# A change to a kernel

A Trainium2 kernel in raw Bass for eight cores. Each change is traced through the code before it is run; then its result is given, and at the end why.

## The inputs

From the reference program:

~~~python
kernel_name = 'mk_conv_preact_d1_conv_nchw128_79d41f'
_drawn_inputs = setup_inputs
def setup_inputs(seed: int = 0):
    np.random.seed(seed)
    _w = jnp.asarray
    def _rec_inputs():
        import jax
        import jax.numpy as jnp
        _gk = jax.random.key(seed)
        x = -8.268e-05 + 0.9999 * jax.random.normal(jax.random.fold_in(_gk, 1), (8, 128, 224, 224), jnp.float32)
        return x
    x = _rec_inputs()
    def _L0_conv_setup():
        import jax, jax.numpy as jnp
        import numpy as np
        WS = 7
        NUM_HEADS = 4
        key = jax.random.key(seed)
        k1, k2, k3 = jax.random.split(key, 3)
        B, C, H, W = (8, 128, 224, 224)
        x = jax.random.normal(k1, (B, C, H, W), dtype=jnp.float32)
        w_qkv = jax.random.normal(k2, (3 * C, C), dtype=jnp.float32) * C ** (-0.5)
        w_proj = jax.random.normal(k3, (C, C), dtype=jnp.float32) * C ** (-0.5)
        return {'x': x, 'w_qkv': w_qkv, 'w_proj': w_proj}
    _L0_conv_all = _L0_conv_setup()
    _L0_conv_in = {k: v for k, v in _L0_conv_all.items() if k in ('w_qkv', 'w_proj', )}
    del _L0_conv_all
    return {
        "x": x,
        "L0_conv_w_qkv": _L0_conv_in["w_qkv"],
        "L0_conv_w_proj": _L0_conv_in["w_proj"],
    }
def setup_inputs(seed=0):
    import zlib
    import numpy as np
    out = dict(_drawn_inputs(seed))
    spreads = {}
    factors = {}
    for name, (base, spread) in spreads.items():
        noise = np.random.default_rng([zlib.crc32(name.encode()), seed]).standard_normal(out[name].shape)
        drawn = base * np.exp(spread * noise) if base else spread * noise
        out[name] = jnp.asarray(drawn.astype(out[name].dtype))
    for name, factor in factors.items():
        out[name] = (out[name] * factor).astype(out[name].dtype)
    return out
~~~

## The kernel

This version passes the check below.

~~~python
import concourse.bass as bass
from concourse import mybir
from contextlib import ExitStack
FP32 = mybir.dt.float32
FP32R = mybir.dt.float32r
ALU = mybir.AluOpType
ACT = mybir.ActivationFunctionType
AX = mybir.AxisListType
WS = 7
N = WS * WS
NH = 4
GROUPS = 32
EPS = 1e-5
def window_attention_groupnorm_kernel(nc, x, w_qkv_t, w_proj_t, group_mean, out):
    P, PIXELS = x.shape
    C = P
    HD = C // NH
    SCALE = HD ** -0.5
    OCT = 8
    TOK = OCT * N
    UNIT = 2 * OCT
    UTOK = UNIT * N
    NUNIT = PIXELS // UTOK
    PAIRS = UNIT // 2
    PN = PAIRS * N
    HALF = P // 2
    UPS = 2
    STRIP = UPS * UTOK
    STRIPS = PIXELS // STRIP
    SLOTS = STRIPS // 2
    PIECES = STRIP // TOK
    COUNTS = PIXELS // TOK
    SLACK = HALF - N + 1
    BANK = 512
    RING = 2
    EXPS = 4
    assert NUNIT * UTOK == PIXELS and STRIPS * STRIP == PIXELS and STRIPS == 2 * SLOTS
    WARM_COUNT, WARM_MEAN, WARM_COEF = 24, 10, 4
    DEV, SPREAD, GROUP_STEPS = 1, 2, 4
    COEF_STEPS = 2
    ctx = ExitStack()
    with ctx:
        def sb(name, shape, dtype=FP32):
            return ctx.enter_context(nc.sbuf_tensor(name, shape, dtype))
        def pb(name, shape):
            return ctx.enter_context(nc.psum_tensor(name, shape, FP32))
        def sem(name):
            return ctx.enter_context(nc.semaphore(name))
        w_qkv = sb("w_qkv", [P, 3 * C])
        w_proj = sb("w_proj", [P, C])
        w_high = sb("w_high", [P, 2, C], FP32R)
        w_low = sb("w_low", [P, 2, C], FP32R)
        bias = sb("bias", [P, 2])
        group = sb("group", [P, P])
        bn = sb("bn", [P, COUNTS, 6])
        mv = sb("mv", [P, 2])
        minus_mean = sb("minus_mean", [P, 1])
        dev = sb("dev", [P, 1])
        spread = sb("spread", [P, 1])
        gvar = sb("gvar", [P, 1])
        minus_half = sb("minus_half", [P, 1])
        coef = sb("coef", [P, 2])
        pixels = sb("pixels", [P, SLOTS, STRIP])
        xn = sb("xn", [P, 2, UNIT, HALF])
        xn_high = sb("xn_high", [P, 2, UTOK], FP32R)
        xn_low = sb("xn_low", [P, 2, UTOK], FP32R)
        keys = sb("keys", [P, 2, UTOK + SLACK])
        queries = sb("queries", [P, 2, UTOK])
        values = sb("values", [P, RING, PAIRS, C])
        expd = sb("expd", [P, EXPS, NH, PN])
        att = sb("att", [P, RING, NH, PN])
        smax = sb("smax", [P, PN])
        half = sb("half", [P, 2, PN])
        den = sb("den", [P, 2, PN])
        rden = sb("rden", [P, 2, PN])
        att_out = sb("att_out", [P, 2, PAIRS, 2, N])
        ps_s = pb("ps_scores", [P, NH, BANK])
        ps_o = pb("ps_out", [P, 2, BANK])
        ps_even = pb("ps_even", [P, BANK])
        ps_odd = pb("ps_odd", [P, BANK])
        GCOL = BANK - 1
        s_w = sem("weights_loaded")
        s_pad = sem("pads_set")
        s_x = [sem(f"strip_loaded{i}") for i in range(SLOTS)]
        s_piece = [sem(f"last_counted_octet_loaded{i}") for i in range(PIECES)]
        s_st = [sem(f"strip_stored{i}") for i in range(SLOTS)]
        s_bn = sem("strip_counted")
        s_mv = sem("channel_stats_ready")
        s_gm = sem("group_mean_in_psum")
        s_c = sem("group_steps_done")
        s_gv = sem("group_var_in_psum")
        s_cp = sem("coef_steps_done")
        s_wh = sem("weights_high_ready")
        s_wl = sem("weights_low_ready")
        s_bias_ps = sem("bias_in_psum")
        s_bias = sem("bias_copied")
        s_xh = sem("unit_high_ready")
        s_k_ps = sem("octet_k_in_psum")
        s_q_ps = sem("octet_q_in_psum")
        s_v_ps = sem("octet_v_in_psum")
        s_s = sem("scores_in_psum")
        s_max = sem("max_ready")
        s_sub = sem("max_subtracted")
        s_e = sem("exp_ready")
        s_half = sem("half_sums_ready")
        s_den = sem("denominator_ready")
        s_r = sem("reciprocal_ready")
        s_o_ps = sem("attended_in_psum")
        s_p = sem("projected")
        s_low = sem("unit_low_ready")
        s_xn = sem("unit_normalised")
        s_even = sem("even_bank_copied")
        s_odd = sem("odd_bank_copied")
        s_free = sem("scores_used")
        s_att = sem("attention_ready")
        s_o = sem("attended_copied")
        s_res = sem("residual_added")
        def need(eng, semaphore, value):
            if value > 0:
                eng.wait_ge(semaphore, value)
        def plain(ap):
            return ap.bitcast(FP32)
        def octet_pixels(g):
            return pixels[:, g // PIECES % SLOTS, g % PIECES * TOK:(g % PIECES + 1) * TOK]
        def unit_pixels(u):
            return pixels[:, u // UPS % SLOTS, u % UPS * UTOK:(u % UPS + 1) * UTOK]
        def by_window(ap):
            return ap.rearrange("p (w n) -> p w n", n=N)
        def unit_tokens(u):
            return xn[:, u % 2, :, 0:N]
        counted = list(range(SLOTS, STRIPS)) + list(range(SLOTS))
        def loads_before(s):
            return (2 if s < SLOTS else 3) - (s % SLOTS == counted[-1])
        def steps(stages):
            offsets = [offset for _, offset in stages]
            for t in range(-max(offsets), NUNIT - min(offsets)):
                for stage, offset in stages:
                    if 0 <= t + offset < NUNIT:
                        stage(t + offset)
        block = ctx.enter_context(nc.Block())
        @block.sync
        def _(sp):
            def load(s):
                sp.dma_start(pixels[:, s % SLOTS, :],
                             x[:, s * STRIP:(s + 1) * STRIP]).then_inc(s_x[s % SLOTS], 16)
            for n, s in enumerate(counted[:-1]):
                need(sp, s_bn, n - SLOTS + 1)
                load(s)
                if n == 1:
                    sp.dma_start(w_qkv[:, :], w_qkv_t).then_inc(s_w, 16)
                    sp.dma_start(w_proj[:, :], w_proj_t).then_inc(s_w, 16)
                    sp.dma_start(group[:, :], group_mean).then_inc(s_w, 16)
            sp.wait_ge(s_bn, SLOTS)
            for o in range(PIECES):
                g = counted[-1] * PIECES + o
                sp.dma_start(octet_pixels(g), x[:, g * TOK:(g + 1) * TOK]).then_inc(s_piece[o], 16)
            for s in range(STRIPS - 1):
                sp.wait_ge(s_o_ps, (s + 1) * UPS + 1)
                sp.dma_start(out[:, s * STRIP:(s + 1) * STRIP],
                             pixels[:, s % SLOTS, :]).then_inc(s_st[s % SLOTS], 16)
                if 0 < s <= SLOTS:
                    sp.wait_ge(s_st[s - 1], 16)
                    load(s - 1 + SLOTS)
            for u in range(NUNIT - UPS, NUNIT):
                sp.wait_ge(s_o_ps, min(u + 2, NUNIT))
                if u == NUNIT - 1:
                    sp.wait_ge(s_res, 1)
                sp.dma_start(out[:, u * UTOK:(u + 1) * UTOK],
                             unit_pixels(u)).then_inc(s_st[SLOTS - 1], 16)
            for slot in range(SLOTS):
                sp.wait_ge(s_st[slot], 16 * (1 + (UPS if slot == SLOTS - 1 else 1)))
        @block.gpsimd
        def _(pool):
            pool.memset(xn[:, :, :, N:], 0.0).then_inc(s_pad, 1)
            pool.memset(keys[:, :, UTOK:], 0.0).then_inc(s_pad, 1)
            pool.memset(minus_half[:, :], -0.5).then_inc(s_pad, 1)
            pool.wait_ge(s_pad, 3)
            def low_part(u):
                pool.wait_ge(s_xh, u + 1)
                pool.tensor_tensor(xn_low[:, u % RING, :], unit_pixels(u), plain(xn_high[:, u % RING, :]),
                                   ALU.subtract).then_inc(s_low, 1)
            for u in range(RING):
                low_part(u)
            pool.wait_ge(s_c, GROUP_STEPS)
            pool.tensor_tensor(coef[:, 0:1], gvar[:, :], minus_half[:, :], ALU.pow).then_inc(s_cp, 1)
            pool.wait_ge(s_cp, 1)
            pool.tensor_tensor(coef[:, 1:2], minus_mean[:, :], coef[:, 0:1],
                               ALU.mult).then_inc(s_cp, 1)
            def sum_halves(u):
                a = expd[:, u % EXPS, :, :]
                pool.wait_ge(s_e, u + 1)
                need(pool, s_den, u)
                pool.tensor_tensor(half[:, :, :], a[:, 0:2, :], a[:, 2:4, :],
                                   ALU.add).then_inc(s_half, 1)
            def normalise_attention(u):
                pool.wait_ge(s_r, u + 1)
                need(pool, s_o_ps, u - RING + 1)
                pool.tensor_tensor(att[:, u % RING, :, :], expd[:, u % EXPS, :, :],
                                   rden[:, u % 2, :].unsqueeze(1).broadcast_to([P, NH, PN]),
                                   ALU.mult).then_inc(s_att, 1)
            def next_low_part(u):
                if u >= RING:
                    low_part(u)
            steps([(next_low_part, 3), (normalise_attention, -2), (sum_halves, 0)])
        @block.scalar
        def _(act):
            def loaded(u):
                s = u // UPS
                act.wait_ge(s_x[s % SLOTS], 16 * loads_before(s))
            def high_part(u):
                loaded(u)
                need(act, s_q_ps, 2 * (u - RING + 1))
                act.activation(xn_high[:, u % RING, :], unit_pixels(u), ACT.Copy).then_inc(s_xh, 1)
            for u in range(RING):
                high_part(u)
            act.wait_ge(s_w, 48)
            act.wait_ge(s_cp, 1)
            act.activation(w_high[:, :, :].rearrange("p a c -> p (a c)"), w_qkv[:, 0:2 * C],
                           ACT.Copy, scale=coef[:, 0:1]).then_inc(s_wh, 1)
            act.wait_ge(s_cp, COEF_STEPS)
            act.wait_ge(s_bias, 1)
            def next_high_part(u):
                if u >= RING:
                    high_part(u)
            def normalise(u):
                loaded(u)
                need(act, s_v_ps, 2 * (u - RING + 1))
                act.activation(unit_tokens(u), by_window(unit_pixels(u)), ACT.Identity,
                               scale=coef[:, 0:1], bias=coef[:, 1:2]).then_inc(s_xn, 1)
            def copy_q(u, o, ps, copied):
                act.wait_ge(s_q_ps, 2 * u + o + 1)
                need(act, s_s, u - RING + 1)
                act.activation(queries[:, u % RING, o * TOK:(o + 1) * TOK], ps[:, 0:TOK],
                               ACT.Identity, bias=bias[:, 0:1]).then_inc(copied, 1)
            def copy_k(u, o, ps, copied):
                act.wait_ge(s_k_ps, 2 * u + o + 1)
                need(act, s_s, u - RING + 1)
                act.activation(keys[:, u % RING, o * TOK:(o + 1) * TOK], ps[:, 0:TOK],
                               ACT.Identity, bias=bias[:, 1:2]).then_inc(copied, 1)
            def copy_v(u, o, ps, copied):
                act.wait_ge(s_v_ps, 2 * u + o + 1)
                need(act, s_o_ps, u - RING + 1)
                act.activation(values[:, u % RING, o * PAIRS // 2:(o + 1) * PAIRS // 2, :],
                               ps[:, :].rearrange("p (a c) -> p a c", c=C),
                               ACT.Copy).then_inc(copied, 1)
            def copy_first_k(u):
                copy_k(u, 0, ps_odd, s_odd)
            def copy_first_q(u):
                copy_q(u, 0, ps_even, s_even)
            def copy_second_q(u):
                copy_q(u, 1, ps_odd, s_odd)
            def copy_first_v(u):
                copy_v(u, 0, ps_even, s_even)
            def copy_second_v(u):
                copy_v(u, 1, ps_odd, s_odd)
            def copy_second_k(u):
                copy_k(u, 1, ps_even, s_even)
            def exp(u):
                a = expd[:, u % EXPS, :, :]
                act.wait_ge(s_sub, u + 1)
                act.activation(a, a, ACT.Exp, scale=-SCALE).then_inc(s_e, 1)
            def copy_attended(u):
                act.wait_ge(s_o_ps, u + 1)
                need(act, s_p, u - 1)
                act.activation(att_out[:, u % 2, :, :, :].rearrange("p a j n -> p j a n"),
                               ps_o[:, :, 0:PN].rearrange("p j (a n) -> p j a n", n=N),
                               ACT.Copy).then_inc(s_o, 1)
            steps([(copy_second_k, 0), (copy_second_v, -4), (exp, -2), (copy_attended, -5),
                   (copy_second_q, 0), (next_high_part, 2), (copy_first_v, -3), (copy_first_k, 1),
                   (copy_first_q, 1), (normalise, -2)])
        @block.tensor
        def _(pe):
            def keep_warm(matmuls):
                for _ in range(matmuls):
                    pe.matmul(ps_odd[:, 0:TOK], xn_high[:, 0, 0:C], xn_high[:, 0, 0:TOK],
                              start=True, stop=True)
            pe.wait_ge(s_xh, 1)
            pe.wait_ge(s_bn, STRIPS - 4)
            keep_warm(WARM_COUNT)
            pe.wait_ge(s_bn, STRIPS)
            keep_warm(WARM_MEAN)
            pe.wait_ge(s_w, 48)
            pe.wait_ge(s_mv, 1)
            pe.matmul(ps_o[:, 0, GCOL:GCOL + 1], group[:, :], mv[:, 0:1], start=True,
                      stop=True).then_inc(s_gm, 1)
            pe.wait_ge(s_c, SPREAD)
            pe.matmul(ps_o[:, 0, GCOL:GCOL + 1], group[:, :], spread[:, :], start=True,
                      stop=True).then_inc(s_gv, 1)
            pe.wait_ge(s_pad, 3)
            keep_warm(WARM_COEF)
            pe.wait_ge(s_cp, COEF_STEPS)
            for w in range(2):
                mm = pe.matmul(ps_o[:, 1, GCOL - w:GCOL - w + 1], w_qkv[:, w * C:(w + 1) * C],
                               coef[:, 1:2], start=True, stop=True)
            mm.then_inc(s_bias_ps, 1)
            pe.wait_ge(s_wl, 1)
            def three_passes(ps, w, u, o):
                high = xn_high[:, u % RING, o * TOK:(o + 1) * TOK]
                low = xn_low[:, u % RING, o * TOK:(o + 1) * TOK]
                pe.matmul(ps[:, 0:TOK], w_high[:, w, :], high, start=True, stop=False)
                pe.matmul(ps[:, 0:TOK], w_high[:, w, :], low, start=False, stop=False)
                return pe.matmul(ps[:, 0:TOK], w_low[:, w, :], high, start=False, stop=True)
            def project_v(u, o, ps):
                for a in range(PAIRS // 2):
                    w = o * OCT + 2 * a
                    mm = pe.matmul(ps[:, a * C:(a + 1) * C],
                                   xn[:, u % 2, w:w + 2, :].rearrange("p j n -> p (j n)"),
                                   w_qkv[:, 2 * C:3 * C], start=True, stop=True)
                return mm
            def first_k(u):
                pe.wait_ge(s_low, 1).then_inc(s_low, -1)
                if u > 0:
                    pe.wait_ge(s_odd, 1).then_inc(s_odd, -1)
                three_passes(ps_odd, 1, u, 0).then_inc(s_k_ps, 1)
            def first_q(u):
                if u > 0:
                    pe.wait_ge(s_even, 1).then_inc(s_even, -1)
                three_passes(ps_even, 0, u, 0).then_inc(s_q_ps, 1)
            def second_k(u):
                pe.wait_ge(s_even, 1).then_inc(s_even, -1)
                three_passes(ps_even, 1, u, 1).then_inc(s_k_ps, 1)
            def second_q(u):
                pe.wait_ge(s_odd, 1).then_inc(s_odd, -1)
                three_passes(ps_odd, 0, u, 1).then_inc(s_q_ps, 1)
            def first_v(u):
                pe.wait_ge(s_xn, 1).then_inc(s_xn, -1)
                pe.wait_ge(s_even, 1).then_inc(s_even, -1)
                project_v(u, 0, ps_even).then_inc(s_v_ps, 1)
            def second_v(u):
                pe.wait_ge(s_odd, 1).then_inc(s_odd, -1)
                project_v(u, 1, ps_odd).then_inc(s_v_ps, 1)
            def scores(u):
                if u > 0:
                    pe.wait_ge(s_free, 1).then_inc(s_free, -1)
                for a in range(PAIRS):
                    for j in range(2):
                        t = (2 * a + j) * N
                        for h in range(NH):
                            rows = slice(h * HD, (h + 1) * HD)
                            mm = pe.matmul(ps_s[j * HALF:(j + 1) * HALF, h, a * N:(a + 1) * N],
                                           keys[rows, u % RING, t:t + HALF],
                                           queries[rows, u % RING, t:t + N], start=True, stop=True)
                mm.then_inc(s_s, 1)
            def attend(u):
                if u == NUNIT - 1:
                    pe.wait_ge(s_even, 1).then_inc(s_even, -1)
                    pe.wait_ge(s_odd, 1).then_inc(s_odd, -1)
                pe.wait_ge(s_att, 1).then_inc(s_att, -1)
                if u > 0:
                    pe.wait_ge(s_res, 1).then_inc(s_res, -1)
                for a in range(PAIRS):
                    for j in range(2):
                        rows = slice(j * HALF, j * HALF + N)
                        for h in range(NH):
                            mm = pe.matmul(ps_o[h * HD:(h + 1) * HD, j, a * N:(a + 1) * N],
                                           values[rows, u % RING, a, h * HD:(h + 1) * HD],
                                           att[rows, u % RING, h, a * N:(a + 1) * N],
                                           start=True, stop=True)
                mm.then_inc(s_o_ps, 1)
            def project(u):
                pe.wait_ge(s_o, 1).then_inc(s_o, -1)
                tokens = att_out[:, u % RING, :, :, :].rearrange("p a j n -> p (a j n)")
                for o in range(2):
                    mm = pe.matmul(ps_o[:, o, 0:TOK], w_proj[:, :],
                                   tokens[:, o * TOK:(o + 1) * TOK], start=True, stop=True)
                mm.then_inc(s_p, 1)
            def step(t):
                for stage, offset in ((project, -5), (first_q, 1), (second_v, -3), (second_k, 1),
                                      (scores, 0), (attend, -4), (second_q, 1), (first_v, -2),
                                      (first_k, 2)):
                    if 0 <= t + offset < NUNIT:
                        stage(t + offset)
            FULL = 5
            TURNS = (NUNIT - 2 - FULL) // 2
            for t in range(-2, FULL):
                step(t)
            with pe.Fori(0, TURNS):
                step(FULL)
                step(FULL + 1)
            for t in range(FULL + 2 * TURNS, NUNIT + 5):
                step(t)
        @block.vector
        def _(dve):
            dve.wait_ge(s_pad, 3)
            for n, s in enumerate(counted):
                if n < STRIPS - 1:
                    dve.wait_ge(s_x[s % SLOTS], 16 * (n // SLOTS + 1))
                for o in range(PIECES):
                    if n == STRIPS - 1:
                        dve.wait_ge(s_piece[o], 16)
                    ins = dve.bn_stats(bn[:, n * PIECES + o, :], octet_pixels(s * PIECES + o))
                ins.then_inc(s_bn, 1)
            dve.wait_ge(s_bn, STRIPS)
            dve.bn_aggr(mv[:, :], bn[:, :, :].rearrange("p a t -> p (a t)")).then_inc(s_mv, 1)
            dve.wait_ge(s_mv, 1)
            dve.wait_ge(s_gm, 1)
            dve.tensor_tensor(dev[:, :], mv[:, 0:1], ps_o[:, 0, GCOL:GCOL + 1],
                              ALU.subtract).then_inc(s_c, 1)
            dve.wait_ge(s_c, DEV)
            dve.scalar_tensor_tensor(spread[:, :], dev[:, :], dev[:, :], mv[:, 1:2], ALU.mult,
                                     ALU.add).then_inc(s_c, 1)
            dve.tensor_tensor(minus_mean[:, :], dev[:, :], mv[:, 0:1], ALU.subtract).then_inc(s_c, 1)
            dve.wait_ge(s_gv, 1)
            dve.tensor_scalar(gvar[:, :], ps_o[:, 0, GCOL:GCOL + 1], EPS, None, ALU.add).then_inc(s_c, 1)
            dve.wait_ge(s_wh, 1)
            dve.scalar_tensor_tensor(w_low[:, :, :].rearrange("p a c -> p (a c)"), w_qkv[:, 0:2 * C],
                                     coef[:, 0:1], plain(w_high[:, :, :]).rearrange("p a c -> p (a c)"),
                                     ALU.mult, ALU.subtract).then_inc(s_wl, 1)
            dve.wait_ge(s_bias_ps, 1)
            dve.tensor_scalar(bias[:, 0:1], ps_o[:, 1, GCOL:GCOL + 1], 1.0, None, ALU.mult)
            dve.tensor_scalar(bias[:, 1:2], ps_o[:, 1, GCOL - 1:GCOL], 1.0, None,
                              ALU.mult).then_inc(s_bias, 1)
            def max_of_heads(u):
                dve.wait_ge(s_s, u + 1)
                need(dve, s_sub, u)
                dve.tensor_reduce(smax[:, :], ps_s[:, :, 0:PN].rearrange("p h n -> p n h"), AX.X,
                                  ALU.max).then_inc(s_max, 1)
            def subtract_max(u):
                dve.wait_ge(s_max, u + 1)
                need(dve, s_half, u - EXPS + 3)
                dve.tensor_tensor(expd[:, u % EXPS, :, :],
                                  smax[:, :].unsqueeze(1).broadcast_to([P, NH, PN]),
                                  ps_s[:, :, 0:PN], ALU.subtract).then_inc(s_sub, 1)
                if u < NUNIT - 1:
                    dve.wait_ge(s_sub, u + 1).then_inc(s_free, 1)
            def sum_heads(u):
                dve.wait_ge(s_half, u + 1)
                dve.tensor_tensor(den[:, u % 2, :], half[:, 0, :], half[:, 1, :],
                                  ALU.add).then_inc(s_den, 1)
            def reciprocal(u):
                dve.wait_ge(s_den, u + 1)
                dve.reciprocal(rden[:, u % 2, :], den[:, u % 2, :]).then_inc(s_r, 1)
            def add_residual(u):
                dve.wait_ge(s_p, u + 1)
                px = unit_pixels(u).rearrange("p (o t) -> p o t", o=2)
                dve.tensor_tensor(px, ps_o[:, :, 0:TOK], px, ALU.add).then_inc(s_res, 1)
            steps([(add_residual, -5), (reciprocal, -2), (max_of_heads, 0), (subtract_max, 0), (sum_heads, -1)])
def kernel(x, L0_conv_w_qkv, L0_conv_w_proj):
    import numpy as np
    import concourse.bacc as bacc
    from concourse.bass_utils import run_bass_kernel_spmd
    x = np.asarray(x)
    B, C, H, W = x.shape
    windows = x.reshape(B, C, H // WS, WS, W // WS, WS).transpose(0, 1, 2, 4, 3, 5)
    windows = np.ascontiguousarray(windows).reshape(B, C, H * W)
    size = C // GROUPS
    shared = {
        "w_qkv_t": np.ascontiguousarray(np.asarray(L0_conv_w_qkv).T),
        "w_proj_t": np.ascontiguousarray(np.asarray(L0_conv_w_proj).T),
        "group_mean": np.kron(np.eye(GROUPS, dtype=np.float32),
                              np.full((size, size), 1.0 / size, np.float32)),
    }
    maps = [{"x": windows[b], **shared} for b in range(B)]
    nc = bacc.Bacc("TRN2", target_bir_lowering=False, num_devices=B)
    args = [nc.dram_tensor(n, a.shape, FP32, kind="ExternalInput").ap() for n, a in maps[0].items()]
    out = nc.dram_tensor("out", windows.shape[1:], FP32, kind="ExternalOutput").ap()
    window_attention_groupnorm_kernel(nc, *args, out)
    r = run_bass_kernel_spmd(nc, maps, core_ids=list(range(B)))
    y = np.stack([r.results[b]["out"] for b in range(B)])
    y = y.reshape(B, C, H // WS, W // WS, WS, WS).transpose(0, 1, 2, 4, 3, 5)
    return np.ascontiguousarray(y).reshape(B, C, H, W)
~~~

## The check

Each version is built for the chip and then run in the instruction-level simulator with its race detector on. The run must end, and the outputs must be finite and agree with the reference within bounds. A version can fail by a data race, a semaphore race, a deadlock, NaN or inf, wrong values, a read of memory that it has not written, or a refusal by the build. The simulator fills memory that was never written with NaN and refuses most reads of bytes that still belong to an earlier tile.

## Change 1, to the kernel above

~~~diff
--- before.py
+++ after.py
@@ -34,10 +34,14 @@
     BANK = 512
     RING = 2
     EXPS = 4
+    VALS = 3
+    EVEN = OCT * (N + 1)
     assert NUNIT * UTOK == PIXELS and STRIPS * STRIP == PIXELS and STRIPS == 2 * SLOTS
-    WARM_COUNT, WARM_MEAN, WARM_COEF = 24, 10, 4
-    DEV, SPREAD, GROUP_STEPS = 1, 2, 4
-    COEF_STEPS = 2
+    EARLY = 26
+    EARLY_SHARE, LATE_SHARE = EARLY / STRIPS, (STRIPS - EARLY) / STRIPS
+    WARM_COUNT, WARM_MEAN, WARM_COEF = 10, 3, 2
+    EARLY_STEPS, LATE_STEPS = 2, 4
+    DEV, SPREAD, MINUS_MEAN, GROUP_STEPS = 3, 4, 5, 6
     ctx = ExitStack()
     with ctx:
         def sb(name, shape, dtype=FP32):
@@ -48,30 +52,36 @@
             return ctx.enter_context(nc.semaphore(name))
         w_qkv = sb("w_qkv", [P, 3 * C])
         w_proj = sb("w_proj", [P, C])
-        w_high = sb("w_high", [P, 2, C], FP32R)
-        w_low = sb("w_low", [P, 2, C], FP32R)
-        bias = sb("bias", [P, 2])
-        group = sb("group", [P, P])
-        bn = sb("bn", [P, COUNTS, 6])
+        w_high = sb("w_high", [P, 3, C], FP32R)
+        w_low = sb("w_low", [P, 3, C], FP32R)
+        mv_early = sb("mv_early", [P, 2])
+        mv_share = sb("mv_share", [P, 2])
+        mv_late = sb("mv_late", [P, 2])
         mv = sb("mv", [P, 2])
+        apart = sb("apart", [P, 1])
+        between = sb("between", [P, 1])
+        var = sb("var", [P, 1])
         minus_mean = sb("minus_mean", [P, 1])
         dev = sb("dev", [P, 1])
         spread = sb("spread", [P, 1])
         gvar = sb("gvar", [P, 1])
         minus_half = sb("minus_half", [P, 1])
-        coef = sb("coef", [P, 2])
+        coef = sb("coef", [P, 1])
         pixels = sb("pixels", [P, SLOTS, STRIP])
-        xn = sb("xn", [P, 2, UNIT, HALF])
-        xn_high = sb("xn_high", [P, 2, UTOK], FP32R)
-        xn_low = sb("xn_low", [P, 2, UTOK], FP32R)
+        xn_high = sb("xn_high", [P, RING, UNIT, HALF], FP32R)
+        xn_low = sb("xn_low", [P, RING, UNIT, HALF], FP32R)
+        centred = sb("centred", [P, UTOK])
         keys = sb("keys", [P, 2, UTOK + SLACK])
         queries = sb("queries", [P, 2, UTOK])
+        values_made = sb("values_made", [P, VALS, PAIRS, C])
         values = sb("values", [P, RING, PAIRS, C])
         expd = sb("expd", [P, EXPS, NH, PN])
+        bn = expd[:, EXPS - 1, 0:2, :].rearrange("p h n -> p (h n)")[:, 0:6 * COUNTS]
+        group = expd[:, EXPS - 1, 2, 0:P]
         att = sb("att", [P, RING, NH, PN])
         smax = sb("smax", [P, PN])
         half = sb("half", [P, 2, PN])
-        den = sb("den", [P, 2, PN])
+        den = sb("den", [P, PN])
         rden = sb("rden", [P, 2, PN])
         att_out = sb("att_out", [P, 2, PAIRS, 2, N])
         ps_s = pb("ps_scores", [P, NH, BANK])
@@ -85,15 +95,15 @@
         s_piece = [sem(f"last_counted_octet_loaded{i}") for i in range(PIECES)]
         s_st = [sem(f"strip_stored{i}") for i in range(SLOTS)]
         s_bn = sem("strip_counted")
+        s_early = sem("early_stats_steps_done")
         s_mv = sem("channel_stats_ready")
         s_gm = sem("group_mean_in_psum")
         s_c = sem("group_steps_done")
         s_gv = sem("group_var_in_psum")
-        s_cp = sem("coef_steps_done")
+        s_cp = sem("coef_ready")
         s_wh = sem("weights_high_ready")
         s_wl = sem("weights_low_ready")
-        s_bias_ps = sem("bias_in_psum")
-        s_bias = sem("bias_copied")
+        s_xc = sem("unit_centred")
         s_xh = sem("unit_high_ready")
         s_k_ps = sem("octet_k_in_psum")
         s_q_ps = sem("octet_q_in_psum")
@@ -107,8 +117,9 @@
         s_r = sem("reciprocal_ready")
         s_o_ps = sem("attended_in_psum")
         s_p = sem("projected")
+        s_val = sem("values_moved")
+        s_last_v = sem("last_values_copied")
         s_low = sem("unit_low_ready")
-        s_xn = sem("unit_normalised")
         s_even = sem("even_bank_copied")
         s_odd = sem("odd_bank_copied")
         s_free = sem("scores_used")
@@ -120,14 +131,14 @@
                 eng.wait_ge(semaphore, value)
         def plain(ap):
             return ap.bitcast(FP32)
+        def unit_part(split, u):
+            return split[:, u % RING, :, 0:N]
         def octet_pixels(g):
             return pixels[:, g // PIECES % SLOTS, g % PIECES * TOK:(g % PIECES + 1) * TOK]
         def unit_pixels(u):
             return pixels[:, u // UPS % SLOTS, u % UPS * UTOK:(u % UPS + 1) * UTOK]
         def by_window(ap):
             return ap.rearrange("p (w n) -> p w n", n=N)
-        def unit_tokens(u):
-            return xn[:, u % 2, :, 0:N]
         counted = list(range(SLOTS, STRIPS)) + list(range(SLOTS))
         def loads_before(s):
             return (2 if s < SLOTS else 3) - (s % SLOTS == counted[-1])
@@ -149,7 +160,7 @@
                 if n == 1:
                     sp.dma_start(w_qkv[:, :], w_qkv_t).then_inc(s_w, 16)
                     sp.dma_start(w_proj[:, :], w_proj_t).then_inc(s_w, 16)
-                    sp.dma_start(group[:, :], group_mean).then_inc(s_w, 16)
+                    sp.dma_start(group, group_mean).then_inc(s_w, 16)
             sp.wait_ge(s_bn, SLOTS)
             for o in range(PIECES):
                 g = counted[-1] * PIECES + o
@@ -171,21 +182,20 @@
                 sp.wait_ge(s_st[slot], 16 * (1 + (UPS if slot == SLOTS - 1 else 1)))
         @block.gpsimd
         def _(pool):
-            pool.memset(xn[:, :, :, N:], 0.0).then_inc(s_pad, 1)
+            pool.memset(plain(xn_high[:, :, :, N:]), 0.0).then_inc(s_pad, 1)
+            pool.memset(plain(xn_low[:, :, :, N:]), 0.0).then_inc(s_pad, 1)
             pool.memset(keys[:, :, UTOK:], 0.0).then_inc(s_pad, 1)
             pool.memset(minus_half[:, :], -0.5).then_inc(s_pad, 1)
-            pool.wait_ge(s_pad, 3)
+            pool.wait_ge(s_pad, 4)
+            pool.wait_ge(s_c, GROUP_STEPS)
+            pool.tensor_tensor(coef[:, :], gvar[:, :], minus_half[:, :], ALU.pow).then_inc(s_cp, 1)
             def low_part(u):
-                pool.wait_ge(s_xh, u + 1)
-                pool.tensor_tensor(xn_low[:, u % RING, :], unit_pixels(u), plain(xn_high[:, u % RING, :]),
-                                   ALU.subtract).then_inc(s_low, 1)
-            for u in range(RING):
-                low_part(u)
-            pool.wait_ge(s_c, GROUP_STEPS)
-            pool.tensor_tensor(coef[:, 0:1], gvar[:, :], minus_half[:, :], ALU.pow).then_inc(s_cp, 1)
-            pool.wait_ge(s_cp, 1)
-            pool.tensor_tensor(coef[:, 1:2], minus_mean[:, :], coef[:, 0:1],
-                               ALU.mult).then_inc(s_cp, 1)
+                if u > 0:
+                    pool.wait_ge(s_xc, u)
+                    pool.wait_ge(s_xh, u + 1)
+                    need(pool, s_val, 16 * (u - 3))
+                    pool.tensor_tensor(unit_part(xn_low, u), by_window(centred[:, :]),
+                                       plain(unit_part(xn_high, u)), ALU.subtract).then_inc(s_low, 1)
             def sum_halves(u):
                 a = expd[:, u % EXPS, :, :]
                 pool.wait_ge(s_e, u + 1)
@@ -195,13 +205,12 @@
             def normalise_attention(u):
                 pool.wait_ge(s_r, u + 1)
                 need(pool, s_o_ps, u - RING + 1)
+                if u >= NUNIT - 4:
+                    pool.wait_ge(s_val, 16 * (u + 1))
                 pool.tensor_tensor(att[:, u % RING, :, :], expd[:, u % EXPS, :, :],
                                    rden[:, u % 2, :].unsqueeze(1).broadcast_to([P, NH, PN]),
                                    ALU.mult).then_inc(s_att, 1)
-            def next_low_part(u):
-                if u >= RING:
-                    low_part(u)
-            steps([(next_low_part, 3), (normalise_attention, -2), (sum_halves, 0)])
+            steps([(low_part, 1), (sum_halves, -1), (normalise_attention, -2)])
         @block.scalar
         def _(act):
             def loaded(u):
@@ -209,52 +218,63 @@
                 act.wait_ge(s_x[s % SLOTS], 16 * loads_before(s))
             def high_part(u):
                 loaded(u)
-                need(act, s_q_ps, 2 * (u - RING + 1))
-                act.activation(xn_high[:, u % RING, :], unit_pixels(u), ACT.Copy).then_inc(s_xh, 1)
-            for u in range(RING):
-                high_part(u)
+                need(act, s_v_ps, 2 * (u - RING + 1))
+                act.activation(unit_part(xn_high, u), by_window(unit_pixels(u)), ACT.Identity,
+                               bias=minus_mean[:, :]).then_inc(s_xh, 1)
+            act.wait_ge(s_c, MINUS_MEAN)
+            high_part(0)
             act.wait_ge(s_w, 48)
             act.wait_ge(s_cp, 1)
-            act.activation(w_high[:, :, :].rearrange("p a c -> p (a c)"), w_qkv[:, 0:2 * C],
-                           ACT.Copy, scale=coef[:, 0:1]).then_inc(s_wh, 1)
-            act.wait_ge(s_cp, COEF_STEPS)
-            act.wait_ge(s_bias, 1)
+            act.activation(w_high[:, :, :].rearrange("p a c -> p (a c)"), w_qkv[:, :],
+                           ACT.Copy, scale=coef[:, :]).then_inc(s_wh, 1)
+            def centre(u):
+                if u > 0:
+                    loaded(u)
+                    if u > 1:
+                        act.wait_ge(s_k_ps, 2 * (u - 1) + 1)
+                    act.activation(centred[:, :], unit_pixels(u), ACT.Identity,
+                                   bias=minus_mean[:, :]).then_inc(s_xc, 1)
             def next_high_part(u):
-                if u >= RING:
+                if u > 0:
                     high_part(u)
-            def normalise(u):
-                loaded(u)
-                need(act, s_v_ps, 2 * (u - RING + 1))
-                act.activation(unit_tokens(u), by_window(unit_pixels(u)), ACT.Identity,
-                               scale=coef[:, 0:1], bias=coef[:, 1:2]).then_inc(s_xn, 1)
+            def projected(ps):
+                return ps[:, 0:EVEN].rearrange("p (w n) -> p w n", w=OCT)[:, :, 0:N]
             def copy_q(u, o, ps, copied):
                 act.wait_ge(s_q_ps, 2 * u + o + 1)
                 need(act, s_s, u - RING + 1)
-                act.activation(queries[:, u % RING, o * TOK:(o + 1) * TOK], ps[:, 0:TOK],
-                               ACT.Identity, bias=bias[:, 0:1]).then_inc(copied, 1)
+                act.activation(by_window(queries[:, u % RING, o * TOK:(o + 1) * TOK]), projected(ps),
+                               ACT.Copy).then_inc(copied, 1)
             def copy_k(u, o, ps, copied):
                 act.wait_ge(s_k_ps, 2 * u + o + 1)
                 need(act, s_s, u - RING + 1)
-                act.activation(keys[:, u % RING, o * TOK:(o + 1) * TOK], ps[:, 0:TOK],
-                               ACT.Identity, bias=bias[:, 1:2]).then_inc(copied, 1)
+                act.activation(by_window(keys[:, u % RING, o * TOK:(o + 1) * TOK]), projected(ps),
+                               ACT.Copy).then_inc(copied, 1)
             def copy_v(u, o, ps, copied):
                 act.wait_ge(s_v_ps, 2 * u + o + 1)
-                need(act, s_o_ps, u - RING + 1)
-                act.activation(values[:, u % RING, o * PAIRS // 2:(o + 1) * PAIRS // 2, :],
+                need(act, s_val, 16 * (u - VALS + 1))
+                act.activation(values_made[:, u % VALS, o * PAIRS // 2:(o + 1) * PAIRS // 2, :],
                                ps[:, :].rearrange("p (a c) -> p a c", c=C),
                                ACT.Copy).then_inc(copied, 1)
             def copy_first_k(u):
-                copy_k(u, 0, ps_odd, s_odd)
+                copy_k(u, 0, ps_even, s_even)
             def copy_first_q(u):
-                copy_q(u, 0, ps_even, s_even)
+                copy_q(u, 0, ps_odd, s_odd)
             def copy_second_q(u):
-                copy_q(u, 1, ps_odd, s_odd)
+                copy_q(u, 1, ps_even, s_even)
             def copy_first_v(u):
-                copy_v(u, 0, ps_even, s_even)
+                copy_v(u, 0, ps_even, s_even if u < NUNIT - 1 else s_last_v)
             def copy_second_v(u):
-                copy_v(u, 1, ps_odd, s_odd)
+                copy_v(u, 1, ps_odd, s_odd if u < NUNIT - 1 else s_last_v)
+            def move_values(u):
+                if u < NUNIT - 1:
+                    act.wait_ge(s_q_ps, 2 * (u + 1) + 1)
+                else:
+                    act.wait_ge(s_last_v, 2)
+                need(act, s_o_ps, u - RING + 1)
+                act.dma_start(values[:, u % RING, :, :],
+                              values_made[:, u % VALS, :, :]).then_inc(s_val, 16)
             def copy_second_k(u):
-                copy_k(u, 1, ps_even, s_even)
+                copy_k(u, 1, ps_odd, s_odd)
             def exp(u):
                 a = expd[:, u % EXPS, :, :]
                 act.wait_ge(s_sub, u + 1)
@@ -265,71 +285,68 @@
                 act.activation(att_out[:, u % 2, :, :, :].rearrange("p a j n -> p j a n"),
                                ps_o[:, :, 0:PN].rearrange("p j (a n) -> p j a n", n=N),
                                ACT.Copy).then_inc(s_o, 1)
-            steps([(copy_second_k, 0), (copy_second_v, -4), (exp, -2), (copy_attended, -5),
-                   (copy_second_q, 0), (next_high_part, 2), (copy_first_v, -3), (copy_first_k, 1),
-                   (copy_first_q, 1), (normalise, -2)])
+            steps([(copy_first_k, 0), (copy_first_q, 0), (centre, 1), (copy_second_q, 0),
+                   (copy_second_k, 0), (next_high_part, 1), (copy_attended, -4), (move_values, -2),
+                   (exp, -1), (copy_first_v, 0), (copy_second_v, 0)])
         @block.tensor
         def _(pe):
             def keep_warm(matmuls):
                 for _ in range(matmuls):
-                    pe.matmul(ps_odd[:, 0:TOK], xn_high[:, 0, 0:C], xn_high[:, 0, 0:TOK],
+                    pe.matmul(ps_odd[:, 0:2 * C], w_qkv[:, 0:C], w_qkv[:, 0:2 * C],
                               start=True, stop=True)
-            pe.wait_ge(s_xh, 1)
+            pe.wait_ge(s_w, 48)
             pe.wait_ge(s_bn, STRIPS - 4)
             keep_warm(WARM_COUNT)
             pe.wait_ge(s_bn, STRIPS)
             keep_warm(WARM_MEAN)
-            pe.wait_ge(s_w, 48)
             pe.wait_ge(s_mv, 1)
-            pe.matmul(ps_o[:, 0, GCOL:GCOL + 1], group[:, :], mv[:, 0:1], start=True,
+            pe.matmul(ps_o[:, 0, GCOL:GCOL + 1], group, mv[:, 0:1], start=True,
                       stop=True).then_inc(s_gm, 1)
             pe.wait_ge(s_c, SPREAD)
-            pe.matmul(ps_o[:, 0, GCOL:GCOL + 1], group[:, :], spread[:, :], start=True,
+            pe.matmul(ps_o[:, 0, GCOL:GCOL + 1], group, spread[:, :], start=True,
                       stop=True).then_inc(s_gv, 1)
-            pe.wait_ge(s_pad, 3)
             keep_warm(WARM_COEF)
-            pe.wait_ge(s_cp, COEF_STEPS)
-            for w in range(2):
-                mm = pe.matmul(ps_o[:, 1, GCOL - w:GCOL - w + 1], w_qkv[:, w * C:(w + 1) * C],
-                               coef[:, 1:2], start=True, stop=True)
-            mm.then_inc(s_bias_ps, 1)
+            pe.wait_ge(s_pad, 4)
             pe.wait_ge(s_wl, 1)
             def three_passes(ps, w, u, o):
-                high = xn_high[:, u % RING, o * TOK:(o + 1) * TOK]
-                low = xn_low[:, u % RING, o * TOK:(o + 1) * TOK]
-                pe.matmul(ps[:, 0:TOK], w_high[:, w, :], high, start=True, stop=False)
-                pe.matmul(ps[:, 0:TOK], w_high[:, w, :], low, start=False, stop=False)
-                return pe.matmul(ps[:, 0:TOK], w_low[:, w, :], high, start=False, stop=True)
+                high = xn_high[:, u % RING, o * OCT:(o + 1) * OCT, 0:N + 1]
+                low = xn_low[:, u % RING, o * OCT:(o + 1) * OCT, 0:N + 1]
+                to = ps[:, 0:EVEN].rearrange("p (w n) -> p w n", w=OCT)
+                pe.matmul(to, w_high[:, w, :], high, start=True, stop=False)
+                pe.matmul(to, w_high[:, w, :], low, start=False, stop=False)
+                return pe.matmul(to, w_low[:, w, :], high, start=False, stop=True)
             def project_v(u, o, ps):
                 for a in range(PAIRS // 2):
                     w = o * OCT + 2 * a
-                    mm = pe.matmul(ps[:, a * C:(a + 1) * C],
-                                   xn[:, u % 2, w:w + 2, :].rearrange("p j n -> p (j n)"),
-                                   w_qkv[:, 2 * C:3 * C], start=True, stop=True)
+                    high = xn_high[:, u % RING, w:w + 2, :].rearrange("p j n -> p (j n)")
+                    low = xn_low[:, u % RING, w:w + 2, :].rearrange("p j n -> p (j n)")
+                    to = ps[:, a * C:(a + 1) * C]
+                    pe.matmul(to, high, w_high[:, 2, :], start=True, stop=False)
+                    pe.matmul(to, high, w_low[:, 2, :], start=False, stop=False)
+                    mm = pe.matmul(to, low, w_high[:, 2, :], start=False, stop=True)
                 return mm
             def first_k(u):
                 pe.wait_ge(s_low, 1).then_inc(s_low, -1)
                 if u > 0:
+                    pe.wait_ge(s_even, 1).then_inc(s_even, -1)
+                three_passes(ps_even, 1, u, 0).then_inc(s_k_ps, 1)
+            def first_q(u):
+                if u > 0:
                     pe.wait_ge(s_odd, 1).then_inc(s_odd, -1)
-                three_passes(ps_odd, 1, u, 0).then_inc(s_k_ps, 1)
-            def first_q(u):
-                if u > 0:
-                    pe.wait_ge(s_even, 1).then_inc(s_even, -1)
-                three_passes(ps_even, 0, u, 0).then_inc(s_q_ps, 1)
+                three_passes(ps_odd, 0, u, 0).then_inc(s_q_ps, 1)
+            def second_q(u):
+                pe.wait_ge(s_even, 1).then_inc(s_even, -1)
+                three_passes(ps_even, 0, u, 1).then_inc(s_q_ps, 1)
             def second_k(u):
-                pe.wait_ge(s_even, 1).then_inc(s_even, -1)
-                three_passes(ps_even, 1, u, 1).then_inc(s_k_ps, 1)
-            def second_q(u):
                 pe.wait_ge(s_odd, 1).then_inc(s_odd, -1)
-                three_passes(ps_odd, 0, u, 1).then_inc(s_q_ps, 1)
+                three_passes(ps_odd, 1, u, 1).then_inc(s_k_ps, 1)
             def first_v(u):
-                pe.wait_ge(s_xn, 1).then_inc(s_xn, -1)
-                pe.wait_ge(s_even, 1).then_inc(s_even, -1)
                 project_v(u, 0, ps_even).then_inc(s_v_ps, 1)
             def second_v(u):
-                pe.wait_ge(s_odd, 1).then_inc(s_odd, -1)
                 project_v(u, 1, ps_odd).then_inc(s_v_ps, 1)
             def scores(u):
+                pe.wait_ge(s_even, 1).then_inc(s_even, -1)
+                pe.wait_ge(s_odd, 1).then_inc(s_odd, -1)
                 if u > 0:
                     pe.wait_ge(s_free, 1).then_inc(s_free, -1)
                 for a in range(PAIRS):
@@ -342,9 +359,6 @@
                                            queries[rows, u % RING, t:t + N], start=True, stop=True)
                 mm.then_inc(s_s, 1)
             def attend(u):
-                if u == NUNIT - 1:
-                    pe.wait_ge(s_even, 1).then_inc(s_even, -1)
-                    pe.wait_ge(s_odd, 1).then_inc(s_odd, -1)
                 pe.wait_ge(s_att, 1).then_inc(s_att, -1)
                 if u > 0:
                     pe.wait_ge(s_res, 1).then_inc(s_res, -1)
@@ -365,51 +379,71 @@
                                    tokens[:, o * TOK:(o + 1) * TOK], start=True, stop=True)
                 mm.then_inc(s_p, 1)
             def step(t):
-                for stage, offset in ((project, -5), (first_q, 1), (second_v, -3), (second_k, 1),
-                                      (scores, 0), (attend, -4), (second_q, 1), (first_v, -2),
-                                      (first_k, 2)):
+                for stage, offset in ((first_k, 0), (first_q, 0), (second_q, 0), (second_k, 0),
+                                      (attend, -4), (scores, 0), (first_v, 0), (second_v, 0),
+                                      (project, -4)):
                     if 0 <= t + offset < NUNIT:
                         stage(t + offset)
             FULL = 5
-            TURNS = (NUNIT - 2 - FULL) // 2
-            for t in range(-2, FULL):
+            TURNS = (NUNIT - FULL) // 2
+            for t in range(FULL):
                 step(t)
             with pe.Fori(0, TURNS):
                 step(FULL)
                 step(FULL + 1)
-            for t in range(FULL + 2 * TURNS, NUNIT + 5):
+            for t in range(FULL + 2 * TURNS, NUNIT + 4):
                 step(t)
         @block.vector
         def _(dve):
-            dve.wait_ge(s_pad, 3)
+            dve.wait_ge(s_pad, 4)
+            def aggregate(to, first, last):
+                return dve.bn_aggr(to, bn[:, 6 * first * PIECES:6 * last * PIECES])
             for n, s in enumerate(counted):
                 if n < STRIPS - 1:
                     dve.wait_ge(s_x[s % SLOTS], 16 * (n // SLOTS + 1))
                 for o in range(PIECES):
                     if n == STRIPS - 1:
                         dve.wait_ge(s_piece[o], 16)
-                    ins = dve.bn_stats(bn[:, n * PIECES + o, :], octet_pixels(s * PIECES + o))
+                    ins = dve.bn_stats(bn[:, 6 * (n * PIECES + o):6 * (n * PIECES + o + 1)],
+                                       octet_pixels(s * PIECES + o))
                 ins.then_inc(s_bn, 1)
+                if n == EARLY:
+                    dve.wait_ge(s_bn, EARLY)
+                    aggregate(mv_early[:, :], 0, EARLY).then_inc(s_early, 1)
+                    dve.wait_ge(s_early, 1)
+                    dve.tensor_scalar(mv_share[:, :], mv_early[:, :], EARLY_SHARE, None,
+                                      ALU.mult).then_inc(s_early, 1)
             dve.wait_ge(s_bn, STRIPS)
-            dve.bn_aggr(mv[:, :], bn[:, :, :].rearrange("p a t -> p (a t)")).then_inc(s_mv, 1)
+            aggregate(mv_late[:, :], EARLY, STRIPS).then_inc(s_early, 1)
+            dve.wait_ge(s_early, 3)
+            dve.scalar_tensor_tensor(mv[:, :], mv_late[:, :], LATE_SHARE, mv_share[:, :], ALU.mult,
+                                     ALU.add).then_inc(s_mv, 1)
+            dve.tensor_tensor(apart[:, :], mv_early[:, 0:1], mv_late[:, 0:1],
+                              ALU.subtract).then_inc(s_early, 1)
+            dve.wait_ge(s_early, LATE_STEPS)
+            dve.scalar_tensor_tensor(between[:, :], apart[:, :], EARLY_SHARE * LATE_SHARE, apart[:, :],
+                                     ALU.mult, ALU.mult).then_inc(s_c, 1)
             dve.wait_ge(s_mv, 1)
+            dve.wait_ge(s_c, 1)
+            dve.tensor_tensor(var[:, :], between[:, :], mv[:, 1:2], ALU.add).then_inc(s_c, 1)
             dve.wait_ge(s_gm, 1)
             dve.tensor_tensor(dev[:, :], mv[:, 0:1], ps_o[:, 0, GCOL:GCOL + 1],
                               ALU.subtract).then_inc(s_c, 1)
             dve.wait_ge(s_c, DEV)
-            dve.scalar_tensor_tensor(spread[:, :], dev[:, :], dev[:, :], mv[:, 1:2], ALU.mult,
+            dve.scalar_tensor_tensor(spread[:, :], dev[:, :], dev[:, :], var[:, :], ALU.mult,
                                      ALU.add).then_inc(s_c, 1)
             dve.tensor_tensor(minus_mean[:, :], dev[:, :], mv[:, 0:1], ALU.subtract).then_inc(s_c, 1)
             dve.wait_ge(s_gv, 1)
             dve.tensor_scalar(gvar[:, :], ps_o[:, 0, GCOL:GCOL + 1], EPS, None, ALU.add).then_inc(s_c, 1)
+            dve.wait_ge(s_c, MINUS_MEAN)
+            dve.wait_ge(s_xh, 1)
+            dve.scalar_tensor_tensor(unit_part(xn_low, 0), by_window(unit_pixels(0)), minus_mean[:, :],
+                                     plain(unit_part(xn_high, 0)), ALU.add,
+                                     ALU.subtract).then_inc(s_low, 1)
             dve.wait_ge(s_wh, 1)
-            dve.scalar_tensor_tensor(w_low[:, :, :].rearrange("p a c -> p (a c)"), w_qkv[:, 0:2 * C],
-                                     coef[:, 0:1], plain(w_high[:, :, :]).rearrange("p a c -> p (a c)"),
+            dve.scalar_tensor_tensor(w_low[:, :, :].rearrange("p a c -> p (a c)"), w_qkv[:, :],
+                                     coef[:, :], plain(w_high[:, :, :]).rearrange("p a c -> p (a c)"),
                                      ALU.mult, ALU.subtract).then_inc(s_wl, 1)
-            dve.wait_ge(s_bias_ps, 1)
-            dve.tensor_scalar(bias[:, 0:1], ps_o[:, 1, GCOL:GCOL + 1], 1.0, None, ALU.mult)
-            dve.tensor_scalar(bias[:, 1:2], ps_o[:, 1, GCOL - 1:GCOL], 1.0, None,
-                              ALU.mult).then_inc(s_bias, 1)
             def max_of_heads(u):
                 dve.wait_ge(s_s, u + 1)
                 need(dve, s_sub, u)
@@ -417,7 +451,7 @@
                                   ALU.max).then_inc(s_max, 1)
             def subtract_max(u):
                 dve.wait_ge(s_max, u + 1)
-                need(dve, s_half, u - EXPS + 3)
+                need(dve, s_den, u - EXPS + 3)
                 dve.tensor_tensor(expd[:, u % EXPS, :, :],
                                   smax[:, :].unsqueeze(1).broadcast_to([P, NH, PN]),
                                   ps_s[:, :, 0:PN], ALU.subtract).then_inc(s_sub, 1)
@@ -425,16 +459,17 @@
                     dve.wait_ge(s_sub, u + 1).then_inc(s_free, 1)
             def sum_heads(u):
                 dve.wait_ge(s_half, u + 1)
-                dve.tensor_tensor(den[:, u % 2, :], half[:, 0, :], half[:, 1, :],
+                dve.tensor_tensor(den[:, :], half[:, 0, :], half[:, 1, :],
                                   ALU.add).then_inc(s_den, 1)
             def reciprocal(u):
                 dve.wait_ge(s_den, u + 1)
-                dve.reciprocal(rden[:, u % 2, :], den[:, u % 2, :]).then_inc(s_r, 1)
+                dve.reciprocal(rden[:, u % 2, :], den[:, :]).then_inc(s_r, 1)
             def add_residual(u):
                 dve.wait_ge(s_p, u + 1)
                 px = unit_pixels(u).rearrange("p (o t) -> p o t", o=2)
                 dve.tensor_tensor(px, ps_o[:, :, 0:TOK], px, ALU.add).then_inc(s_res, 1)
-            steps([(add_residual, -5), (reciprocal, -2), (max_of_heads, 0), (subtract_max, 0), (sum_heads, -1)])
+            steps([(max_of_heads, 0), (subtract_max, 0), (add_residual, -4), (sum_heads, -1),
+                   (reciprocal, -1)])
 def kernel(x, L0_conv_w_qkv, L0_conv_w_proj):
     import numpy as np
     import concourse.bacc as bacc
~~~

### Trace

1. The hunks in order.
- Constants: adds VALS=3, EVEN=400, EARLY=26 and the shares; renumbers the `s_c` steps and warm counts.
- Buffers: `w_high`/`w_low` grow to three blocks; the split `xn_high`/`xn_low` become padded [P,2,16,64]; adds `centred`, `values_made` and small statistics; drops `xn` and `bias`; `bn` and `group` become views of `expd` slot 3; `den` gets one slot.
- Semaphores: adds `s_early`, `s_xc`, `s_val`, `s_last_v`; drops `s_bias*` and `s_xn`.
- Sync: `group` DMA goes to the view.
- Pool: pads of both splits, `coef` alone, `low_part` from `centred`, new waits on `s_val`.
- Scalar: centring, Copy evacuations from 50-wide windows, values through a DMA, new stage order.
- Tensor: k, q and v in three FP32R passes, new order, no bias matmuls.
- Vector: statistics in two parts, unit 0's low part, `den` reuse, new order.

2. Sizes: UTOK=784, NUNIT=64, STRIPS=32, PN=392. Per-partition bytes: `w_qkv` 1536, `w_proj` 512, `w_high`+`w_low` 3072, `pixels` 100352, splits 16384, `centred` 3136, `keys` 6400, `queries` 6272, `values_made` 12288, `values` 8192, `expd` 25088, `att` 12544, `smax` 1568, `half` 3136, `den` 1568, `rden` 3136, `att_out` 6272. The sum is 211456. Thirteen small tensors at 32 bytes add 416, giving 211872. The Trainium skill's SBUF page gives about 208 KiB, which is 212992. It fits by about 1,000 bytes. PSUM stays at 4+2+1+1 = 8 banks.

3. Do the `expd` aliases collide? `bn` needs 6*128=768 of 784 columns; `group` is 128 columns of head 2. Slot 3 is first overwritten by `subtract_max(3)`, later on the vector queue than the wait on `s_gv`. That wait follows both `group` matmuls, and the aggregates were waited through `s_early`. Closed.

4. Statistics counts: `s_early` goes 1 `mv_early`, 2 `mv_share`, 3 `mv_late`, 4 `apart`. `s_c` goes 1 `between`, 2 `var`, 3 `dev`, 4 `spread`, 5 `minus_mean`, 6 `gvar`. DEV=3, SPREAD=4, MINUS_MEAN=5 and GROUP_STEPS=6 match. Mean is the weighted sum; variance adds `EARLY_SHARE * LATE_SHARE` times the squared gap, which is the exact combination. At n=26 the early aggregate reads the first 26 counted strips after `wait_ge(s_bn, EARLY)`. `minus_mean = dev - mean` is minus the group mean, so centring followed by scaled weights replaces the old bias.

5. Padding and operands: `high` reads columns 0:50 of each window; column 49 is zeroed by the two `plain(...)` memsets, and PE waits `s_pad` 4. Output is 8*50=400 columns, within one bank. Copies take `[:, :, 0:N]`. In `project_v` each start clears the bank's bits only after earlier column groups have finished, so no open group loses its sum. The memsets write FP32 zeros under an FP32R name; no printed line or page forbids it.

6. `s_low` now has two producers. Can unit 1's increment meet unit 0's wait? `low_part(1)` needs `s_xc` 1, and `centre(1)` is behind `copy_first_k(0)`, which waits for `first_k(0)`, which has already decremented. The same chain holds later, through `s_xh`. Closed.

7. Banks at step t: `first_k` takes even (from `copy_first_v(t-1)`), `first_q` odd, `second_q` even, `second_k` odd, `scores` takes both, then the v matmuls write. Each ACT copy waits for a PE matmul after the previous decrement, so no count reaches 2. The last v copies use `s_last_v`, which `move_values(63)` waits to 2. PE turns: steps 0..4, 29 loops of two, then 63..67; parity matches RING.

8. Split slots: `high_part(u)` waits `s_v_ps` 2*(u-1), so unit u-2's v matmuls are done; `low_part(u)` follows through `s_xh`. `centre(u)` waits `s_k_ps` 2*(u-1)+1, after `low_part(u-1)`. Closed.

9. Who orders `values` before `attend(u)`? `normalise_attention(u)` follows `low_part(u+3)`, whose wait is only 16*u. However, PE runs `first_k(u+4)` before `attend(u)`, and `low_part(u+4)` waits 16*(u+1). Units 60..63 have the explicit wait. The overwritten slot is covered by `s_o_ps` >= u-1, and `values_made` by `s_val` 16*(u-2).

10. Is one `s_val` sound for several DMAs? `move_values(0)` issues at t=2 and `move_values(1)` at t=3; `copy_first_v(3)` then waits 16. Waits before the second issue: `copy_first_v(2)` needs 0, and `low_part(3)` needs 0. Nothing proves move 0 complete when move 1 is issued. The Trainium skill's DMA page says two in-flight DMAs sharing a semaphore can fill each other's count. This is a real formal weakness. In time, move 0 has a whole step of matmuls and copies ahead of move 1, against roughly 2 µs fixed DMA cost, and both run on one queue over the same 128-partition split. Simulated overlap is therefore unlikely; whether the detector objects without overlap is not settled by the code.

11. `den` has one slot: may `sum_heads(u)` overwrite it before `reciprocal(u-1)` has read it? Between them the vector queue runs `max_of_heads(u+1)` and waits on `s_max` and `s_sub` for later instructions. Only u=63 lacks that, with `reciprocal(62)` ahead in the same queue. The Trainium skill calls the vector queue strict FIFO and says the next op waits for the pipe to empty; its stale case is read-after-write. This is a write after a read, so the order holds.

12. `subtract_max(u)` waits `s_den` u-1, thus `sum_halves(u-2)`, which is behind `normalise_attention(u-4)` on each Pool core. The `expd` slot is free. `rden` is covered in the same way through `s_half`.

13. Deadlock: at t, `attend(t-4)` needs Pool's trip t-2 and `add_residual(t-5)`; `project(t-4)` needs `copy_attended(t-4)`, which ACT reaches before `exp(t-1)`. For u=60, `normalise_attention(60)` needs `move_values(60)`, issued on ACT at t=62 and needing `attend(58)`, whose attention came at Pool trip 60. For u=63, `move_values(63)` needs `attend(61)`, which needs only move 61. No cycle.

14. Weighing: the arithmetic, the bank turns and the slot reuse close. The riskiest new access is the `values` DMA read by `attend`, closed by `need(pool, s_val, 16 * (u - 3))` ahead of `first_k(u+4)`. Its shared semaphore is the one open item and would appear as a semaphore race. The transfers are a full step apart, so a pass is the likelier forecast, with C as the main rival.

Verdict before the run: it passes the check (chance of passing: 62 in 100).

### Result

The version failed with a semaphore race.

~~~text
SemaphoreRace: Pool (I-249) waits for semaphore $161 values_moved >= 16, which can be met by Activation (I-927) (incremented it to 16) and also by Activation (I-953) (incremented it to 32): on hardware the wait may pass after either.
~~~

## Trying a fix

Step 10 names this fault. Pool I-249 waits `values_moved` >= 16, as `low_part(4)` does; Activation I-927 and I-953 match `move_values(0)` and `move_values(1)`. A repair can order each move after its predecessor's completion; a wait in `move_values` serves every reader of the count.

~~~diff
--- before.py
+++ after.py
@@ -272,4 +272,5 @@
                     act.wait_ge(s_last_v, 2)
                 need(act, s_o_ps, u - RING + 1)
+                need(act, s_val, 16 * u)
                 act.dma_start(values[:, u % RING, :, :],
                               values_made[:, u % VALS, :, :]).then_inc(s_val, 16)
~~~

Move u now starts only once moves 0 to u-1 have added 16 * u, so an uncounted increment follows the counted ones for every waiter. No cycle appears: move u-1 is already issued, and up to u=61 `copy_first_v(u+2)` waits for the same count later in that scalar step. No space changes. The remaining risk is a hidden fault, chiefly the single `den` slot at unit 63, where only vector queue order separates `reciprocal(62)` from `sum_heads(63)`. Chance of passing: 85 in 100.

The patched version failed with a data race.

~~~text
RaceCondition: Single-core race (core 0)
WRITE(den) without proper synchronization with prior op READ(den) which is DVE instruction #455, but this WRITE is only synchronized with DVE instructions through #454.
Prior Instruction I-5409 : DVE Reciprocal wait:S[denominator_ready]>=63 out=[dt.float32@rden_set:[[784, 128], [1, 392]]] in=[dt.float32@den_set:[[392, 128], [1, 392]]]  update:S[reciprocal_ready]++1
Current Instruction I-5413 : DVE TensorTensor wait:S[half_sums_ready]>=64 out=[dt.float32@den_set:[[392, 128], [1, 392]]] in=[dt.float32@half_set:[[784, 128], [1, 392]], dt.float32@half_set+392:[[784, 128], [1, 392]]] op=AluOpType.add  update:S[denominator_ready]++1
~~~

### A second try, on top of the first

The semaphore race is gone, and a second fault that it hid now shows. The current instruction, I-5413, is `sum_heads(63)`: it waits `half_sums_ready` >= 64 and writes `den`. The prior one, I-5409, is `reciprocal(62)`, which waits `denominator_ready` >= 63 and reads `den`. The write is synchronised only through DVE instruction 454, one short of the read, 455. For earlier units, `max_of_heads(u+1)` and `subtract_max(u+1)` stand between the two, and waits on their counts cover the read. At u=63 neither exists, and `sum_halves(63)` needs `s_den` 63, not `s_r` 63. The change set this off by cutting `den` from two slots to one. Step 11 saw the missing wait but let queue order stand for completion. A repair can make the write wait for the reciprocal's count; doing so in `sum_heads` keeps the single slot, since a second costs 1568 bytes against about 1,000 free.

~~~diff
--- before.py
+++ after.py
@@ -461,4 +461,5 @@
             def sum_heads(u):
                 dve.wait_ge(s_half, u + 1)
+                need(dve, s_r, u)
                 dve.tensor_tensor(den[:, :], half[:, 0, :], half[:, 1, :],
                                   ALU.add).then_inc(s_den, 1)
~~~

`sum_heads(u)` now waits until `reciprocal_ready` has reached u, which `reciprocal(u-1)` supplies from a step earlier in the same queue, so the wait cannot deadlock and the read of `den` is complete before the write. `s_r` only counts up and has one producer. No space is added. The run had reached the last unit, so little remains unexecuted; what is left is another fault in the closing steps or wrong values in the final comparison. Chance of passing: 92 in 100.

The patched version passed the check.

The pass confirms both cures: the wait in `move_values` orders the DMAs, and `need(dve, s_r, u)` orders the reuse of `den`. The second hunk was not tested alone, and nothing was run on a chip. The first gives up any overlap between two moves of `values`; the change's structure stays. The second adds order that the check lacked only at unit 63, since for earlier units waits already made cover the read.

## Why change 1 failed

For a wait for at least a count, an uncounted increment is safe if it is ordered after the wait or after the increments that the wait counted. Move 1 was ordered after neither. Before the change `values` was written by ACT copies, so no two DMAs in flight shared a count for it. The first patch supplies the second kind of order for every move.

The second fault has another rule: the detector does not take an earlier place in the vector queue as proof that a read is complete. A later write needs a wait that covers the read, or an explicit drain. Two slots of `den` had put that write one unit further away.

A chip could be harmed by the first fault: the Trainium skill's DMA page says that two DMAs in flight on one semaphore can fill each other's count. `attend(0)` could then read incomplete `values`. How often is not known. Nothing in the runs shows that a chip would get the `den` reuse wrong.

The trace in hindsight. Step 10 found the shared semaphore and the missing wait between moves 0 and 1, then excused it: "Simulated overlap is therefore unlikely; whether the detector objects without overlap is not settled by the code." The run settles it: order has to come from waits, not from typical durations. Nor does "one queue" help, because the SDMA engines that share a DMA finish independently, and the semaphore counts them.

Step 9 is false for the failing version where it takes the count `16*(u+1)` as proof that move u has landed. Its claim for `values_made` fails in the same way: move u-2 is issued ahead of `copy_first_v(u)`, so the wait for 16*(u-2) does not prove that move u-3 has landed. In the patched version both counts are proof. Step 14 closed the `values` read with the same wait and so ranked a pass too high. Step 6 asked of `s_low` whether a later increment can meet an earlier wait; put to `s_val`, that question fails at units 0 and 1.

Step 11 picked out u=63 correctly, but its conclusion "so the order holds" did not survive the second run. It let queue order replace the wait that the detector requires, although `s_r` offered one at no cost in space.

To carry over. When a change adds a stream of DMAs that count on one semaphore, show by waits alone, not by estimated time, that each later DMA that a wait does not count is ordered after that wait or after the completion of those it counts. When a change removes a buffer slot, check the write that follows each read of it for a wait or an explicit drain that covers that read, even on the same engine, and check the last unit separately, where the stages that supplied such waits have run out.
